# A change to a kernel

A Trainium2 kernel in raw Bass. Each change is traced through the code before it is run; then its result is given, and at the end why.

## The inputs

The reference program's inputs, by name, type and shape:

~~~text
L0_attn_x: float32 [2, 4096, 512]
L0_attn_Wk: float32 [512, 512]
L0_attn_Wr: float32 [512, 512]
L0_attn_Wo: float32 [512, 512]
L0_attn_time_decay: float32 [512]
L0_attn_time_first: float32 [512]
L0_ffn_gamma1: float32 [512]
L0_ffn_Wq: float32 [512, 512]
L0_ffn_bq: float32 [512]
L0_ffn_Wdown: float32 [512, 64]
L0_ffn_bdown: float32 [64]
L0_ffn_Wup: float32 [64, 1024]
L0_ffn_bup: float32 [1024]
L0_ffn_Wo: float32 [512, 512]
L0_ffn_bo: float32 [512]
L0_ffn_gamma2: float32 [512]
L0_ffn_Wg: float32 [512, 8]
L0_ffn_bg: float32 [8]
L0_ffn_We: float32 [8, 512, 512]
~~~

## The kernel

This version passes the check below. Parts that the changes do not touch are left out, as marked.

~~~python
from contextlib import ExitStack
import numpy as np
import concourse.bass as bass
from concourse import mybir
P = 128
B, L, C = 2, 4096, 512
T = 256
SUB = T // P
NT = B * L // T
CB = C // P
H, HD = 16, 32
LAT = 64
E = 8
G = 32
NJ = T // G
# ... lines 16 to 25 stand in the diff
F32, F16, I32 = mybir.dt.float32, mybir.dt.float16, mybir.dt.int32
RMAX = bass.bass_isa.ReduceOp.max
class Tile:
    def __init__(self, n, par, chunk):
# ... lines 30 to 34 left out
class Steps:
    def __init__(self, sem, unit=1, **counts):
        self.sem, self.unit, self.first, self.total = sem, unit, {}, 0
        for step, count in counts.items():
            self.first[step] = (self.total, count)
            self.total += count
    def done(self, tile, step, k=-1):
        first, count = self.first[step]
        assert k < count
        k = k % count
        return self.sem, tile.n * (self.total * self.unit) + (first + k + 1) * self.unit
# ... lines 46 to 48 left out
IX = {name: n for n, name in enumerate(FIRST)}
BQ, BD, BU = 8, 9, 10
O_, C_, Q_, K_ = 8, 9, 10, 11
# ... lines 52 to 64 left out
ATT_USES = ([("T", 0), ("T", 1), ("D", 0), ("Q", 0), ("Q", 1), ("K", 0), ("K", 1), ("V", 0), ("V", 1),
# ... lines 66 to 68 left out
ATT_RING = 4
ATT_BANK = {use: n % ATT_RING for n, use in enumerate(ATT_USES)}
TURNED_M = ATT_BANK["M", 7]
def att_before(use):
# ... lines 73 to 76 left out
    for m in range(len(ATT_USES) - 1, -1, -1):
        if ATT_BANK[ATT_USES[m]] == ATT_BANK[use]:
            return ATT_USES[m], True
PE_ORDER = [
    ("mix_turn", 0), ("moe", 0), ("moe", 1), ("att_turn", 0), ("mix_k", 0), ("att_latent", 0), ("att_q", 0),
    ("moe", 2), ("att_up", 0), ("mix_v", 0), ("moe", 3), ("moe", 4), ("moe", 5), ("att_max", 0), ("att_max", 1),
    ("att_max", 2), ("att_max", 3), ("moe", 6), ("att_m", 0), ("moe", 7), ("moe", 8), ("att_scores", 0),
    ("att_scores", 1), ("moe", 9), ("att_probs", 0), ("att_scores", 2), ("att_probs", 1), ("att_scores", 3),
    ("att_probs", 2), ("att_scores", 4), ("moe", 10), ("att_probs", 3), ("att_scores", 5), ("att_probs", 4),
    ("moe", 11), ("att_scores", 6), ("att_probs", 5), ("att_scores", 7), ("att_probs", 6), ("att_probs", 7),
    ("moe", 12), ("moe", 13), ("att_project", 0), ("moe", 14), ("moe", 15), ("att_turn2", 0), ("mix_project", 0),
    ("att_gate", 0),
# ... lines 89 to 95 stand in the diff
    ("att_probs", 3), ("att_probs", 4), ("mix_sum", 1), ("mix_value", 1), ("moe", 10), ("att_probs", 5), ("moe", 11),
    ("att_probs", 6), ("att_probs", 7), ("att_back", 0), ("mix_scan", 1), ("mix_rec", 2), ("moe", 12), ("moe", 13),
    ("att_project", 0), ("mix_rec", 3), ("mix_gate", 1), ("moe", 14), ("mix_split", 1), ("pre_stats", 0), ("moe", 15),
    ("pre_norm", 0), ("att_turn2", 0), ("mix_project", 0),
# ... lines 100 to 106 stand in the diff
    ("att_back", 0), ("moe", 12), ("moe", 13), ("moe", 14), ("moe", 15), ("att_square", 0), ("mix_num", 1),
# ... lines 108 to 115 stand in the diff
]
def build(nc, x, wk, wr, wo1, decay, first, gamma1, wq, bq, wdown, bdown, wup, bup, wo2, bo, gamma2,
          wg, bg, we, ident_in, kmask_in, qmask_in, out):
    with ExitStack() as ctx:
        def sb(name, shape, dt=F32):
            return ctx.enter_context(nc.sbuf_tensor(name, shape, dt))
        def sem(name):
            return ctx.enter_context(nc.semaphore(name))
        ctx.enter_context(nc.allow_non_contiguous_dma(reason="short columns of constants"))
        bank = [ctx.enter_context(nc.psum_tensor(f"bank{n}", [P, 512], F32)) for n in range(8)]
        moe_bank, mix_bank, att_bank = bank[0:2], bank[2:4], bank[4:8]
        w16 = {name: sb(f"w_{name}", [P, 2, CB, C], F16) for name in BIG}
        w16["d"] = sb("w_d", [P, 2, CB, 2 * LAT], F16)
        w16["g"] = sb("w_g", [P, 2, CB, E], F16)
        w16["u"] = sb("w_u", [P, 2, 2 * C], F16)
        ident = sb("ident", [P, P])
# ... lines 132 to 138 stand in the diff
        scl = sb("scl", [P, NW, CB])
        col = sb("col", [P, 24])
        ee = sb("ee", [P, SUB, E])
        half4 = sb("half4", [P, 2, SUB])
# ... lines 143 to 149 stand in the diff
        k32 = xk[:, :].rearrange("p (b t) -> p b t", b=CB)
        v32 = sb("v32", [P, CB, T])
        xo16 = sb("xo16", [P, 2, CB, T], F16)
        wkv = sb("wkv", [P, 3, HF, T + 1])
        e1, e2, ev, zz = (sb(n, [P, HF, T]) for n in ("e1", "e2", "ev", "zz"))
# ... lines 155 to 158 left out
        x2 = sb("x2", [P, SUB, C])
        hrow = sb("hrow", [P, SUB * C])
        h_rows = hrow[:, :].rearrange("p (s c) -> p s c", s=SUB)
        on = hrow[:, :].rearrange("p (g d) -> p g d", d=HD)
        ht = sb("ht", [P, 1024])
        ht16 = ht[:, :].bitcast(F16).rearrange("p (l b t) -> p l b t", l=2, b=CB)
        ot32 = ht[:, :].rearrange("p (b t) -> p b t", b=CB)
        c32, c16 = sb("c32", [P, T]), sb("c16", [P, T], F16)
        t32 = sb("t32", [P, 2, T])
# ... lines 168 to 176 stand in the diff
        var2, rs2, nb2 = sb("var2", [P, 2, SUB]), sb("rs2", [P, 2, SUB]), sb("nb2", [P, 2, SUB])
        ve3, rs3 = sb("ve3", [P, SUB]), sb("rs3", [P, SUB])
        msq = sb("msq", [P, SUB])
        gl, gmx, gsum = sb("gl", [P, SUB, E]), sb("gmx", [P, SUB]), sb("gsum", [P, SUB])
        gates = sb("gates", [P, SUB, E])
        h2t = sb("h2t", [P, 2, CB, T], F16)
        acc = sb("acc", [P, SUB, C])
        def grouped(split16, half_):
            return split16[:, half_, :, :].rearrange("p b t -> p (b t)").rearrange("p (g b j) -> p g b j", g=G, b=CB)
# ... lines 186 to 189 left out
        for name, after in zip(BIG[2:], BIG[3:]):
# ... lines 191 to 212 left out
        x_in = Steps(sem("x_in"), 16, x=1)
        res_in = Steps(sem("res_in"), 16, x=1)
        stack_in = Steps(sem("stack_in"), 16, qk=16)
        m_in = Steps(sem("m_in"), 16, m=2)
        stored = Steps(sem("stored"), 16, out=1)
        mix_pe = Steps(sem("mix_pe"), T=2, K=2, V=2, O=2)
        mix_act = Steps(sem("mix_act"), x_hi=2, k=2, v=2, ra_0=2, rb_0=2, e1_0=1, e2_0=1, r_0=1, th_0=1, o_hi_0=1,
# ... lines 220 to 223 left out
        pre_dve = Steps(sem("pre_dve"), stats=2, idle=1, aggr=2, shift=1)
        pre_act = Steps(sem("pre_act"), norm=2)
        pre_pool = Steps(sem("pre_pool"), eps=1, rstd=1)
        mix_dve = Steps(sem("mix_dve"), x_lo=2,
# ... lines 228 to 240 stand in the diff
        def mix_reader(use, k):
            return {"T": (mix_dve, "x_lo", k), "K": (mix_act, "k", k), "V": (mix_act, "v", k),
                    "O": (mix_dve, "x1", k)}[use]
# ... lines 244 to 250 stand in the diff
            def iteration(i, par, chunk):
                flat = isinstance(i, int)
                tiles = {}
                if not flat or i + 1 < NT:
# ... lines 255 to 259 left out
                if not flat or 2 <= i:
                    tiles["moe"] = Tile(i - 2, par, chunk - 1)
# ... lines 262 to 283 left out
        def _(sp):
# ... lines 285 to 296 left out
            for f in range(4):
                sp.dma_start(bkcol[f * HD:(f + 1) * HD, :], bup_v[0, f]).then_inc(const_in, 16)
                sp.dma_start(bvcol[f * HD:(f + 1) * HD, :], bup_v[1, f]).then_inc(const_in, 16)
# ... lines 300 to 324 left out
            def att_up(t, _):
                for src, dst, name, first in ((qo16, qs, "q", (0, 1)), (k16, ks, "k", ())):
                    rest = 2 if first else 1
                    for f in range(4):
                        for n in first:
                            if f == 0 and n == 0:
                                sp.wait_ge(*att_act.done(t, name))
                            sp.dma_start(dst[n * HD:(n + 1) * HD, :, f, :],
                                         grouped(src, 0)[f * HD:(f + 1) * HD].rearrange("p g b j -> p g (b j)")).then_inc(stack_in.sem, 16)
                    sp.wait_ge(*att_pool.done(t, f"{name}_lo"))
                    for f in range(4):
                        sp.dma_start(dst[rest * HD:(rest + 1) * HD, :, f, :],
                                     grouped(src, 1)[f * HD:(f + 1) * HD].rearrange("p g b j -> p g (b j)")).then_inc(stack_in.sem, 16)
# ... lines 338 to 348 left out
        def _(pool):
# ... lines 350 to 352 left out
            pool.wait_ge(set_dve, MAXES)
# ... lines 354 to 358 left out
            def pre_stats(t, _):
                pool.wait_ge(*pre_dve.done(t, "aggr"))
                nc.gpsimd.tensor_tensor(ve1[:, :], mv1[:, :, 1], eps_ln[:, :], ALU.add).then_inc(pre_pool.sem, 1)
                pool.wait_ge(*pre_pool.done(t, "eps"))
                nc.gpsimd.tensor_tensor(rs1[:, :], ve1[:, :], half, ALU.pow).then_inc(pre_pool.sem, 1)
            def mix_sum(t, h):
                pool.wait_ge(*mix_dve.done(t, f"zv_{h}"))
                nc.gpsimd.tensor_tensor(zz[:, :, :], wkv[:, 2, :, 0:T], zz[:, :, :], ALU.add).then_inc(mix_pool.sem, 1)
            def mix_num(t, h):
                pool.wait_ge(*mix_dve.done(t, f"a_{h}"))
                nc.gpsimd.tensor_tensor(ev[:, :, :], wkv[:, 1, :, 0:T], ev[:, :, :], ALU.add).then_inc(mix_pool.sem, 1)
            def att_stats(t, _):
                pool.wait_ge(*att_dve.done(t, "var"))
                nc.gpsimd.tensor_tensor(rs2[:, :, :], var2[:, :, :], half4[:, :, :], ALU.pow).then_inc(att_pool.sem, 1)
            def att_rest(t, _):
                for s in range(SUB):
                    pool.wait_ge(*att_act.done(t, "xn", s))
                    nc.gpsimd.tensor_tensor(x2[:, s, :], x2[:, s, :], bo_row[:, :], ALU.add).then_inc(att_pool.sem, 1)
            def lo_half(t, step, dst):
                for b in range(CB):
                    pool.wait_ge(*att_act.done(t, step, 2 * b + 1))
                    nc.gpsimd.tensor_tensor(grouped(dst, 1)[:, :, b, :], t32[:, b % 2, :].rearrange("p (g j) -> p g j", g=G),
                                            grouped(dst, 0)[:, :, b, :], ALU.subtract).then_inc(att_pool.sem, 1)
            def att_q(t, _):
# ... lines 383 to 388 stand in the diff
                pool.wait_ge(*att_pool.done(t, "rms", 0))
                nc.gpsimd.tensor_tensor(rs3[:, :], ve3[:, :], half, ALU.pow).then_inc(att_pool.sem, 1)
            def moe_acc(t, _):
                if t.back(1):
                    pool.wait_ge(*stored.done(t.back(1), "out"))
                else:
                    pool.wait_ge(lo_done, len(SPLITS))
# ... lines 396 to 402 stand in the diff
            act.wait_ge(const_in, 16 * CONSTS)
            nc.scalar.activation(ecol[:, :], wcol[:, :], ACT.Exp).then_inc(set_act, 1)
            def split_block(n):
# ... lines 406 to 413 left out
                nc.scalar.activation(w16_block(name, 0, b), turned(n) if name in TURNED else f32_block(name, b), ACT.Copy,
                                     scale=scl[:, IX[name], b:b + 1]).then_inc(hi_done, 1)
# ... lines 416 to 420 left out
            act.wait_ge(set_dve, SCALES)
# ... lines 422 to 440 left out
            def mix_v(t, _):
# ... lines 442 to 445 left out
            def mix_exp(t, h):
                act.wait_ge(*mix_dve.done(t, f"dd_{h}"))
                for c in range(HF):
                    nc.scalar.activation(e1[:, c, :], e2[:, c, :], ACT.Relu, bias=ecol[:, HF * h + c:HF * h + c + 1]).then_inc(mix_act.sem, 1)
# ... lines 450 to 454 left out
                nc.scalar.activation(e1[:, :, :], e1[:, :, :], ACT.Exp, scale=-1.0).then_inc(mix_act.sem, 1)
                act.wait_ge(*mix_act.done(t, f"rb_{h}"))
                nc.scalar.activation(e2[:, :, :], e2[:, :, :], ACT.Exp, scale=-1.0).then_inc(mix_act.sem, 1)
                nc.scalar.activation(zz[:, :, :], zz[:, :, :], ACT.Exp).then_inc(mix_act.sem, 1)
            def mix_num(t, h):
                act.wait_ge(*mix_dve.done(t, f"a_{h}"))
                nc.scalar.activation(e1[:, :, :], v32[:, HF * h:HF * h + HF, :], ACT.Tanh, scale=0.5).then_inc(mix_act.sem, 1)
# ... lines 462 to 465 left out
            def att_norm(t, _):
                act.wait_ge(*att_dve.done(t, "shift"))
                if t.back(1):
                    act.wait_ge(*att_pe.done(t.back(1), "T21"))
                for s in range(SUB):
                    nc.scalar.activation(h_rows[:, s, :], x1[t.par][:, s, :], ACT.Identity, bias=nb2[:, 1, s:s + 1], scale=rs2[:, 1, s:s + 1])\
                        .then_inc(att_act.sem, 1)
            def att_rest(t, _):
                if t.back(1):
                    act.wait_ge(*acc_pool.done(t.back(1), "acc"))
                for s in range(SUB):
                    nc.scalar.activation(x2[:, s, :], x1[t.par][:, s, :], ACT.Identity, bias=nb2[:, 0, s:s + 1], scale=rs2[:, 0, s:s + 1])\
                        .then_inc(att_act.sem, 1)
            def att_turn(t, _):
                for b in range(2):
                    act.wait_ge(*att_pe.done(t, f"T{b}"))
                    nc.scalar.activation(ht16[:, 0, 2 * b:2 * b + 2, :], att_bank[ATT_BANK["T", b]][:, :], ACT.Copy, scale=XS)\
                        .then_inc(att_act.sem, 1)
            def att_latent(t, _):
                act.wait_ge(*att_pe.done(t, "D0"))
                nc.scalar.activation(c32[:, :], att_bank[ATT_BANK["D", 0]][:, 0:T], ACT.Identity, bias=bds[:, 0:1], scale=colof["c"])\
                    .then_inc(att_act.sem, 1)
                act.wait_ge(*att_act.done(t, "c", 0))
                nc.scalar.activation(c16[:, :], c32[:, :], ACT.Copy).then_inc(att_act.sem, 1)
            def att_q(t, _):
                heads(t, "Q", "q", qo16, colof["q"], bqs, "q_lo", None)
            def heads(t, use, step, dst, scale, bias, lo, before):
                for b in range(CB):
                    act.wait_ge(*att_pe.done(t, f"{use}{b // 2}"))
                    if b >= 2:
                        act.wait_ge(*att_pool.done(t, lo, b - 2))
                    elif before:
                        act.wait_ge(*att_pool.done(t, before, b + 2))
                    nc.scalar.activation(t32[:, b % 2, :], att_bank[ATT_BANK[use, b // 2]][:, (b % 2) * T:(b % 2) * T + T],
                                         ACT.Identity, bias=bias[:, b:b + 1], scale=scale).then_inc(att_act.sem, 1)
                    act.wait_ge(*att_act.done(t, step, 2 * b))
                    nc.scalar.activation(grouped(dst, 0)[:, :, b, :], t32[:, b % 2, :].rearrange("p (g j) -> p g j", g=G), ACT.Copy)\
                        .then_inc(att_act.sem, 1)
            def att_up(t, _):
                heads(t, "K", "k", k16, colof["kk"], bks, "k_lo", "q_lo")
                if t.back(1):
                    act.wait_ge(*att_dve.done(t.back(1), "ot_lo"))
# ... lines 508 to 525 stand in the diff
                    act.wait_ge(*att_dve.done(t, "x2", s))
                    nc.scalar.activation(h_rows[:, s, :], x2[:, s, :], ACT.Square, scale=float(C) ** -0.5,
                                         accum_out=msq[:, s:s + 1]).then_inc(att_act.sem, 1)
            def att_norm2(t, _):
                act.wait_ge(*att_pool.done(t, "rms"))
                for s in range(SUB):
                    nc.scalar.activation(h_rows[:, s, :], x2[:, s, :], ACT.Copy, scale=rs3[:, s:s + 1]).then_inc(att_act.sem, 1)
            def att_turn2(t, _):
# ... lines 534 to 537 left out
                for b in range(2):
                    act.wait_ge(*att_pe.done(t, f"T2{b}"))
                    nc.scalar.activation(h2t[:, 0, 2 * b:2 * b + 2, :], att_bank[ATT_BANK["T2", b]][:, :], ACT.Copy, scale=XS)\
                        .then_inc(att_act.sem, 1)
            def moe_gate(t, _):
                act.wait_ge(*gate_dve.done(t, "gsub"))
                nc.scalar.activation(gl[:, :, :], gl[:, :, :], ACT.Exp).then_inc(gate_act.sem, 1)
# ... lines 545 to 551 stand in the diff
            count = [0]
            def link(ins):
                count[0] += 1
                ins.then_inc(set_dve, 1)
                dve.wait_ge(set_dve, count[0])
            def mark(ins):
                count[0] += 1
                ins.then_inc(set_dve, 1)
            V = nc.vector
# ... lines 561 to 566 stand in the diff
            link(V.memset(carry[1][:, 1:3, :], 0.0))
            assert count[0] == MAX_DONE
            def largest(name):
                dve.wait_ge(weight_in[name], 16 * len(home[name]))
                b = 0
                for part in home[name]:
                    mark(V.tensor_reduce(mx[:, IX[name], b:b + part.shape[1]], part, AX, ALU.max, apply_absolute_value=True))
# ... lines 574 to 609 left out
            def p(n):
                n = IX[n] if isinstance(n, str) else n
                return pw2[:, n:n + 1]
            def i_(n):
                return inv[:, n:n + 1]
            def scale_weights(names):
# ... lines 616 to 618 left out
                for name in names:
                    if name in GAMMA_OF:
                        mark(V.tensor_tensor(scl[:, IX[name], :], scl[:, IX[name], :], gam[:, GAMMA_OF[name], :], ALU.mult))
            scale_weights(FIRST)
            def product(dst, a, b, factor):
                mark(V.tensor_scalar(dst, a, b, factor, ALU.mult, ALU.mult))
            def times(dst, a, factor):
                mark(V.tensor_scalar(dst, a, factor, None, ALU.mult))
            times(colof["k"], p("k"), 2.0 ** -25)
            times(colof["v"], p("r"), 2.0 ** -25)
            product(colof["o"], p(O_), p("o1"), 2.0 ** -28)
            times(colof["o_hi"], i_(O_), 2.0 ** 13)
# ... lines 631 to 639 stand in the diff
            times(colof["t2"], i_(K_), 2.0 ** 11)
            times(colof["t3"], i_(C_), 2.0 ** 14)
            dve.wait_ge(set_dve, count[0])
# ... lines 643 to 648 stand in the diff
            assert count[0] == SCALES, count[0]
            def split_block(n):
                name, b = SPLITS[n]
                dve.wait_ge(hi_done, n + 1)
                V.scalar_tensor_tensor(out=w16_block(name, 1, b), in0=turned(n) if name in TURNED else f32_block(name, b),
                                       scalar=scl[:, IX[name], b:b + 1], in1=w16_block(name, 0, b),
                                       op0=ALU.mult, op1=ALU.subtract).then_inc(lo_done, 1)
# ... lines 656 to 677 left out
            def lo(out_, in_, scale, hi):
                return V.scalar_tensor_tensor(out=out_, in0=in_, scalar=scale, in1=hi, op0=ALU.mult, op1=ALU.subtract)
            def pre_stats(t, _):
# ... lines 681 to 687 left out
            def pre_norm(t, _):
                dve.wait_ge(*pre_pool.done(t, "rstd"))
                V.scalar_tensor_tensor(out=nb1[:, :], in0=mv1[:, :, 0], scalar=-1.0, in1=rs1[:, :], op0=ALU.mult, op1=ALU.mult)\
                    .then_inc(pre_dve.sem, 1)
            def mix_turn(t, _):
                for b in range(2):
                    dve.wait_ge(*mix_act.done(t, "x_hi", b))
                    lo(xo16[:, 1, 2 * b:2 * b + 2, :], mix_bank[b][:, :], XS, xo16[:, 0, 2 * b:2 * b + 2, :]).then_inc(mix_dve.sem, 1)
            def mix_decay(t, h):
                V.tensor_copy(wkv[:, :, :, 0], carry[t.par][:, :, HF * h:HF * h + HF]).then_inc(mix_dve.sem, 1)
# ... lines 698 to 711 left out
            def mix_sum(t, h):
# ... lines 713 to 721 left out
            def mix_scan(t, h):
# ... lines 723 to 725 left out
                V.tensor_copy(carry[t.par][:, :, HF * h:HF * h + HF], wkv[:, :, :, T]).then_inc(mix_dve.sem, 1)
# ... lines 727 to 730 left out
            def mix_gate(t, h):
                dve.wait_ge(*mix_pool.done(t, f"num_{h}"))
                dve.wait_ge(*mix_dve.done(t, f"rec_{h}"))
                V.tensor_tensor(ev[:, :, :], ev[:, :, :], zz[:, :, :], ALU.mult).then_inc(mix_dve.sem, 1)
                dve.wait_ge(*mix_dve.done(t, f"y_{h}"))
                dve.wait_ge(*mix_act.done(t, f"th_{h}"))
                V.scalar_tensor_tensor(out=ev[:, :, :], in0=e1[:, :, :], scalar=1.0, in1=ev[:, :, :],
                                       op0=ALU.add, op1=ALU.mult).then_inc(mix_dve.sem, 1)
# ... lines 739 to 742 left out
            def mix_project(t, _):
                dve.wait_ge(*res_in.done(t, "x"))
                for s in range(SUB):
                    dve.wait_ge(*mix_pe.done(t, "O", s))
                    V.scalar_tensor_tensor(out=x1[t.par][:, s, :], in0=mix_bank[s][:, :], scalar=colof["o"],
                                           in1=x1[t.par][:, s, :], op0=ALU.mult, op1=ALU.add).then_inc(mix_dve.sem, 1)
            def att_stats(t, _):
# ... lines 750 to 758 left out
                V.tensor_scalar(var2[:, 0, :], mv2[:, :, 1], LN_EPS, None, ALU.add).then_inc(att_dve.sem, 1)
                V.tensor_scalar(var2[:, 1, :], mv2[:, :, 1], 1.0 + RMS_EPS, LN_EPS * RMS_EPS, ALU.mult, ALU.add).then_inc(att_dve.sem, 1)
            def att_norm(t, _):
                dve.wait_ge(*att_pool.done(t, "rstd"))
# ... lines 763 to 765 left out
            def att_turn(t, _):
                for b in range(2):
                    dve.wait_ge(*att_act.done(t, "h_hi", b))
                    lo(ht16[:, 1, 2 * b:2 * b + 2, :], att_bank[ATT_BANK["T", b]][:, :], XS, ht16[:, 0, 2 * b:2 * b + 2, :])\
                        .then_inc(att_dve.sem, 1)
            def att_latent(t, _):
                dve.wait_ge(*att_act.done(t, "c"))
                V.tensor_tensor(c16[LAT:2 * LAT, :], c32[LAT:2 * LAT, :], c16[LAT:2 * LAT, :], ALU.subtract).then_inc(att_dve.sem, 1)
            def att_stack(t, _):
                dve.wait_ge(*att_act.done(t, "k"))
                for f in range(4):
                    for n in (0, 2):
                        V.tensor_copy(ks[n * HD:(n + 1) * HD, :, f, :],
# ... lines 779 to 785 stand in the diff
                    V.tensor_reduce(mcol[:, 4 * k:4 * k + 4], att_bank[ATT_BANK["M", k]][:, :].rearrange("p (g x) -> p g x", g=4),
                                    AX, ALU.max).then_inc(att_dve.sem, 1)
            def att_m(t, _):
                turned_m = att_bank[TURNED_M][0:G, 0:P]
                dve.wait_ge(*att_pe.done(t, "MT0"))
                V.tensor_scalar(m16[:, 0, :], turned_m, -2.0 ** -14, None, ALU.mult).then_inc(att_dve.sem, 1)
# ... lines 792 to 809 stand in the diff
                    dve.wait_ge(*att_pe.done(t, f"O{s}"))
                    dve.wait_ge(*att_pool.done(t, "xb", s))
                    V.scalar_tensor_tensor(out=x2[:, s, :], in0=att_bank[ATT_BANK["O", s]][:, :], scalar=colof["x2"],
                                           in1=x2[:, s, :], op0=ALU.mult, op1=ALU.add).then_inc(att_dve.sem, 1)
            def att_turn2(t, _):
                for b in range(2):
                    dve.wait_ge(*att_act.done(t, "h2_hi", b))
                    lo(h2t[:, 1, 2 * b:2 * b + 2, :], att_bank[ATT_BANK["T2", b]][:, :], XS, h2t[:, 0, 2 * b:2 * b + 2, :])\
                        .then_inc(att_dve.sem, 1)
            def moe_gate(t, _):
                def bcast(a):
                    return a[:, :].unsqueeze(2).to_broadcast([P, SUB, E])
                dve.wait_ge(*att_pe.done(t, "G0"))
                V.scalar_tensor_tensor(out=gl[:, :, :].rearrange("p s e -> p (s e)"), in0=att_bank[ATT_BANK["G", 0]][:, 0:SUB * E],
                                       scalar=colof["g"], in1=bg_row[:, :, :].rearrange("p s e -> p (s e)"),
                                       op0=ALU.mult, op1=ALU.add).then_inc(gate_dve.sem, 1)
                dve.wait_ge(*gate_dve.done(t, "gl"))
                V.tensor_reduce(gmx[:, :], gl[:, :, :], AX, ALU.max).then_inc(gate_dve.sem, 1)
                dve.wait_ge(*gate_dve.done(t, "gmax"))
                V.tensor_tensor(gl[:, :, :], gl[:, :, :], bcast(gmx), ALU.subtract).then_inc(gate_dve.sem, 1)
                dve.wait_ge(*gate_act.done(t, "ge"))
                V.tensor_reduce(gsum[:, :], gl[:, :, :], AX, ALU.add).then_inc(gate_dve.sem, 1)
# ... lines 832 to 834 left out
                V.tensor_tensor(gl[:, :, :], gl[:, :, :], bcast(gmx), ALU.mult).then_inc(gate_dve.sem, 1)
                dve.wait_ge(*gate_dve.done(t, "gmul"))
                V.tensor_tensor(gates[:, :, :], gl[:, :, :], ee[:, :, :], ALU.mult).then_inc(gate_dve.sem, 1)
            def moe(t, u):
# ... lines 839 to 842 left out
                if u >= SUB:
                    dve.wait_ge(*moe_dve.done(t, "u", u - SUB))
                dve.wait_ge(*moe_pe.done(t, "u", u))
                V.scalar_tensor_tensor(out=acc[:, s, :], in0=moe_bank[u % 2][:, :], scalar=gates[:, s, e:e + 1],
# ... lines 847 to 853 stand in the diff
        @block.tensor
        def _(pe):
            PASSES = ((0, 0), (1, 0), (0, 1))
            def product(dst, blocks):
                last = len(blocks) * len(PASSES) - 1
                n = 0
                for left, right in blocks:
                    for a, b in PASSES:
                        ins = nc.tensor.matmul(dst, left(a), right(b), start=(n == 0), stop=(n == last))
                        n += 1
                return ins
            def split_block(n):
# ... lines 866 to 870 left out
                for r in range(CB):
                    ins = nc.tensor.transpose(turned(n)[:, r * P:(r + 1) * P], f32_block(name, r)[:, b * P:(b + 1) * P], ident[:, :])
                ins.then_inc(turn_done, 1)
# ... lines 874 to 880 left out
            def turn(rows_, banks, steps, sem_, waits):
                for b in range(2):
                    waits(b)
                    for c in range(2):
                        for s in range(SUB):
                            ins = nc.tensor.transpose(banks[b][:, c * T + s * P:c * T + (s + 1) * P],
                                                      rows_[:, s, (2 * b + c) * P:(2 * b + c + 1) * P], ident[:, :])
                    ins.then_inc(sem_, 1)
# ... lines 889 to 911 left out
            def mix_in(t, use, name):
                for b in range(2):
                    mix_free(t, use, b)
                    for c in range(2):
                        ins = channel(mix_bank[b][:, c * T:(c + 1) * T], name, 2 * b + c, xo16)
# ... lines 917 to 922 left out
            def mix_v(t, _):
# ... lines 924 to 931 left out
            def att_turn(t, _):
                pe.wait_ge(*att_act.done(t, "h"))
                turn(h_rows, [att_bank[ATT_BANK["T", b]] for b in range(2)], att_pe, att_pe.sem, lambda b: att_free(t, "T", b))
            def att_latent(t, _):
# ... lines 936 to 939 left out
                channel(att_bank[ATT_BANK["D", 0]][:, 0:T], "d", 0, ht16).then_inc(att_pe.sem, 1)
            def att_q(t, _):
                for b in range(2):
                    att_free(t, "Q", b)
                    for c in range(2):
                        ins = channel(att_bank[ATT_BANK["Q", b]][:, c * T:(c + 1) * T], "q", 2 * b + c, ht16)
                    ins.then_inc(att_pe.sem, 1)
            def att_up(t, _):
                pe.wait_ge(*att_dve.done(t, "c_lo"))
                for n, use in enumerate("KV"):
                    for b in range(2):
                        att_free(t, use, b)
                        for c in range(2):
                            blk = n * CB + 2 * b + c
                            for a in range(2):
                                ins = nc.tensor.matmul(att_bank[ATT_BANK[use, b]][:, c * T:(c + 1) * T],
                                                       w16["u"][:, a, blk * P:(blk + 1) * P], c16[:, :], start=(a == 0), stop=(a == 1))
                        ins.then_inc(att_pe.sem, 1)
            def group(stacked, n_rows, g):
                return stacked[0:n_rows, g, :, :].rearrange("p f x -> p (f x)")
            def att_max(t, n):
# ... lines 961 to 965 left out
                for k in range(2 * n, 2 * n + 2):
                    att_free(t, "M", k)
                    for n in range(4):
                        ins = nc.tensor.matmul(att_bank[ATT_BANK["M", k]][:, n * P:(n + 1) * P],
                                               group(qs, SCAN_ROWS, 4 * k + n), group(ks, SCAN_ROWS, 4 * k + n), start=True, stop=True)
                    ins.then_inc(att_pe.sem, 1)
            def att_m(t, _):
                pe.wait_ge(*att_dve.done(t, "smax"))
                nc.tensor.transpose(att_bank[TURNED_M][0:G, 0:P], mcol[:, :], ident[:, :]).then_inc(att_pe.sem, 1)
            def att_scores(t, k):
                if k == 0:
                    pe.wait_ge(*m_in.done(t, "m"))
                att_free(t, "S", k)
                for n in range(4):
                    ins = nc.tensor.matmul(att_bank[ATT_BANK["S", k]][:, n * P:(n + 1) * P],
                                           group(ks, SCAN_ROWS + 2, 4 * k + n), group(qs, SCAN_ROWS + 2, 4 * k + n), start=True, stop=True)
# ... lines 982 to 993 stand in the diff
                for s in range(SUB):
                    att_free(t, "O", s)
                    token(att_bank[ATT_BANK["O", s]][:, :], "o2", s, qo16).then_inc(att_pe.sem, 1)
            def att_turn2(t, _):
                pe.wait_ge(*att_act.done(t, "h2"))
                turn(h_rows, [att_bank[ATT_BANK["T2", b]] for b in range(2)], att_pe, att_pe.sem, lambda b: att_free(t, "T2", b))
            def att_gate(t, _):
                pe.wait_ge(*att_dve.done(t, "h2_lo"))
                att_free(t, "G", 0)
                for s in range(SUB):
                    ins = token(att_bank[ATT_BANK["G", 0]][:, s * E:(s + 1) * E], "g", s, h2t)
                ins.then_inc(att_pe.sem, 1)
            def moe(t, u):
# ... lines 1007 to 1012 left out
                token(moe_bank[u % 2][:, :], f"e{u // SUB}", u % SUB, h2t).then_inc(moe_pe.sem, 1)
            pipeline(pe, PE_ORDER, {"mix_turn": mix_turn, "mix_k": mix_k, "mix_v": mix_v, "mix_project": mix_project,
                          "att_turn": att_turn, "att_latent": att_latent, "att_q": att_q, "att_up": att_up, "att_max": att_max, "att_m": att_m, "att_scores": att_scores, "att_probs": att_probs,
# ... lines 1016 to 1024 stand in the diff
    j = np.arange(H * T) % NJ
    same = (j[None, :] == np.arange(NJ)[:, None]).astype(np.float16)
    km = same * np.float16(2.0 ** 15)
    qm = (1 - same) * np.float16(-65504.0)
    km = np.concatenate([km, np.full((2, H * T), 2.0 ** 14, np.float16)])
    return np.ascontiguousarray(km), np.ascontiguousarray(qm)
_INS = ["attn_x", "attn_Wk", "attn_Wr", "attn_Wo", "attn_time_decay", "attn_time_first", "ffn_gamma1",
        "ffn_Wq", "ffn_bq", "ffn_Wdown", "ffn_bdown", "ffn_Wup", "ffn_bup", "ffn_Wo", "ffn_bo",
        "ffn_gamma2", "ffn_Wg", "ffn_bg", "ffn_We"]
# ... lines 1034 to 1040 stand in the diff
    args = [nc.dram_tensor(n, a.shape, mybir.dt.from_np(a.dtype), kind="ExternalInput").ap() for n, a in arrays.items()]
    out = nc.dram_tensor("result", (B, L, C), F32, kind="ExternalOutput").ap()
    build(nc, *args, out)
    r = run_bass_kernel_spmd(nc, [arrays], core_ids=[0])
    return r.results[0]["result"]
~~~

## The check

Each version is built for the chip and then run in the instruction-level simulator with its race detector on. The run must end, and the outputs must be finite and agree with the reference within bounds. A version can fail by a data race, a semaphore race, a deadlock, NaN or inf, wrong values, a read of memory that it has not written, or a refusal by the build. The simulator fills memory that was never written with NaN and refuses most reads of bytes that still belong to an earlier tile. The race detector takes semaphore waits and drains, with what follows from them, as order. Queue order serves between TensorE's matmuls and transposes, except in the row-tile case below; on another engine it does not order a compute instruction's write after an earlier compute instruction's read, whatever the distance. It also counts as data races, when nothing orders them, two engines on one PSUM bank and 32-partition quadrant, reads included; two matmuls from different row tiles of one tiling mode into one bank and quadrant; and two Pool instructions in which different Q7 cores both read or both write the same 16 partitions, the cores being counted from each operand's start partition. A wait on an engine's compute instruction covers its earlier compute instructions. Most reads of SBUF or PSUM bytes last written under another tensor's name are refused, padding included.

## Change 1, to the kernel above

~~~diff
--- before.py
+++ after.py
@@ -16,10 +16,13 @@
 HF = CB // 2
 F = H // CB
 XS = 2048.0
+PS = 4096.0
+OT = 8.0
 NEG_INF = -1e38
 ZMAX = 64.0
 LN_EPS, RMS_EPS = 1e-5, 1e-6
 SCAN_ROWS = 3 * HD + NJ
+VW = 2 * HD + 2
 ALU = mybir.AluOpType
 ACT = mybir.ActivationFunctionType
 AX = mybir.AxisListType.X
@@ -89,7 +92,7 @@
 ]
 DVE_ORDER = [
     ("att_stats", 0), ("att_norm", 0), ("mix_turn", 0), ("moe_gate", 0), ("att_turn", 0), ("moe", 0), ("moe", 1),
-    ("att_latent", 0), ("moe", 2), ("mix_decay", 0), ("att_stack", 0), ("att_vt", 0), ("moe", 3), ("mix_sum", 0),
+    ("att_latent", 0), ("moe", 2), ("mix_decay", 0), ("att_stack", 0), ("att_vt", 0), ("att_vlo", 0), ("moe", 3), ("mix_sum", 0),
     ("moe", 4), ("mix_value", 0), ("att_max", 0), ("att_max", 1), ("att_max", 2), ("att_max", 3), ("moe", 5),
     ("att_m", 0), ("moe", 6), ("mix_scan", 0), ("mix_rec", 0), ("moe", 7), ("mix_rec", 1), ("mix_gate", 0),
     ("moe", 8), ("att_probs", 0), ("mix_split", 0), ("att_probs", 1), ("mix_decay", 1), ("att_probs", 2), ("moe", 9),
@@ -100,7 +103,7 @@
 ]
 ACT_ORDER = [
     ("mix_turn", 0), ("att_norm", 0), ("moe_gate", 0), ("moe", 0), ("att_turn", 0), ("moe", 1), ("mix_k", 0),
-    ("moe", 2), ("moe", 3), ("att_latent", 0), ("att_q", 0), ("att_up", 0), ("mix_v", 0), ("mix_exp", 0), ("moe", 4),
+    ("moe", 2), ("moe", 3), ("att_latent", 0), ("att_q", 0), ("att_up", 0), ("att_vt", 0), ("mix_v", 0), ("mix_exp", 0), ("moe", 4),
     ("moe", 5), ("moe", 6), ("moe", 7), ("att_rest", 0), ("att_scores", 0), ("att_scores", 1), ("moe", 8),
     ("mix_num", 0), ("mix_split", 0), ("moe", 9), ("att_scores", 2), ("att_scores", 3), ("att_scores", 4),
     ("mix_exp", 1), ("att_scores", 5), ("moe", 10), ("att_scores", 6), ("att_scores", 7), ("moe", 11),
@@ -108,8 +111,9 @@
     ("att_norm2", 0), ("mix_split", 1), ("att_turn2", 0), ("pre_norm", 0),
 ]
 POOL_ORDER = [
-    ("att_stats", 0), ("moe_acc", 0), ("att_q", 0), ("att_up", 0), ("mix_sum", 0), ("mix_num", 0), ("mix_sum", 1),
-    ("att_rest", 0), ("mix_num", 1), ("att_square", 0), ("moe", 15), ("pre_stats", 0),
+    ("att_stats", 0), ("moe_acc", 0), ("att_q", 0), ("att_up", 0), ("mix_sum", 0), ("mix_num", 0), ("att_rest", 0), ("att_scores", 0), ("att_scores", 1), ("att_scores", 2), ("att_scores", 3), ("att_scores", 4), ("att_scores", 5),
+    ("mix_sum", 1),("att_scores", 6), ("att_scores", 7),
+    ("mix_num", 1), ("att_square", 0), ("moe", 15), ("pre_stats", 0),
 ]
 SP_ORDER = [
     ("mix_k", 0), ("att_up", 0), ("att_m", 0), ("pre_load", 0), ("moe_store", 0),
@@ -132,7 +136,7 @@
         wcol, ecol, ucol = sb("wcol", [P, CB]), sb("ecol", [P, CB]), sb("ucol", [P, CB])
         gam = sb("gam", [P, 2, CB])
         bqcol, bkcol, bvcol, bdcol = sb("bqcol", [P, CB]), sb("bkcol", [P, CB]), sb("bvcol", [P, CB]), sb("bdcol", [P, 1])
-        bqs, bks, bds = sb("bqs", [P, CB]), sb("bks", [P, CB]), sb("bds", [P, 1])
+        bqs, bks, bvs, bds = sb("bqs", [P, CB]), sb("bks", [P, CB]), sb("bvs", [P, CB]), sb("bds", [P, 1])
         bo_row, bg_row = sb("bo_row", [P, C]), sb("bg_row", [P, SUB, E])
         mx = sb("mx", [P, NW, CB])
         bound, pw2, inv = sb("bound", [P, NW + 4]), sb("pw2", [P, NW]), sb("inv", [P, NW])
@@ -143,7 +147,7 @@
         half = half4[:, 0, :]
         eps_ln, eps_rms, idle = sb("eps_ln", [P, SUB]), sb("eps_rms", [P, SUB]), sb("idle", [P, 1])
         ones4 = sb("ones4", [P, CB])
-        names = ["k", "v", "o", "o_hi", "c", "q", "kk", "vv", "soft", "ot_hi", "x2", "g", "t0", "t1", "t2", "t3", "t4"]
+        names = ["k", "v", "o", "o_hi", "c", "q", "kk", "soft", "x2", "g", "t0", "t1", "t2", "t3", "t4"]
         colof = {name: col[:, n:n + 1] for n, name in enumerate(names)}
         xk = sb("xk", [P, 1024])
         xk_rows = xk[:, :].rearrange("p (s c) -> p s c", s=SUB)
@@ -168,9 +172,12 @@
         qo16 = sb("qo16", [P, 2, CB, T], F16)
         k16 = sb("k16", [P, 2, CB, T], F16)
         va32 = ht[:, :].rearrange("p (g b j) -> p g b j", g=G, b=CB)
-        vp = sb("vp", [P, G, HD + 1])
+        vt32 = on
+        vp = sb("vp", [P, G, VW], F16)
         qs, ks = sb("qs", [P, G, F, CB * NJ], F16), sb("ks", [P, G, F, CB * NJ], F16)
         pr = sb("pr", [P, 2, 4 * P])
+        pr16 = sb("pr16", [P, 2, 2, 4 * P], F16)
+        plog = sb("plog", [P, 1])
         mcol, m16 = sb("mcol", [P, G]), sb("m16", [G, 2, P], F16)
         rden = sb("rden", [P, G])
         st2, mv2 = sb("st2", [P, SUB, 6]), sb("mv2", [P, SUB, 2])
@@ -228,13 +235,13 @@
                         **{f"{s}_{h}": c for h in (0, 1) for s, c in wkv_steps}, x1=2)
         mix_pool = Steps(sem("mix_pool"), **{f"{s}_{h}": c for h in (0, 1) for s, c in wkv_pool})
         att_pe = Steps(sem("att_pe"), **{step: 1 for n, k in ATT_USES for step in ([f"{n}{k}"] + ["MT0"] * (f"{n}{k}" == "M7"))})
-        att_act = Steps(sem("att_act"), h=2, h_hi=2, c=2, q=8, k=8, v=4, xn=2, ex=8, ot_hi=2, sq=2,
+        att_act = Steps(sem("att_act"), h=2, h_hi=2, c=2, q=8, k=8, v=4, v_hi=1, xn=2, ex=16, ot_hi=2, sq=2,
                         h2=2, h2_hi=2)
         att_dve = Steps(sem("att_dve"), stats=2, idle=1, aggr=2, var=2, shift=2, h_lo=2, c_lo=1, stack=8,
-                        vt=1, smax=8, m_hi=1, m_lo=1, norm=16, ot=1, ot_lo=2, x2=2, h2_lo=2)
+                        vt=1, v_lo=1, smax=8, m_hi=1, m_lo=1, norm=24, ot=1, ot_lo=2, x2=2, h2_lo=2)
         gate_dve = Steps(sem("gate_dve"), gl=1, gmax=1, gsub=1, gsum=1, grec=1, gmul=1, gates=1)
         gate_act = Steps(sem("gate_act"), ge=1)
-        att_pool = Steps(sem("att_pool"), rstd=1, q_lo=4, k_lo=4, xb=2, rms=2)
+        att_pool = Steps(sem("att_pool"), rstd=1, q_lo=4, k_lo=4, xb=2, p_lo=8, rms=2)
         acc_pool = Steps(sem("acc_pool"), acc=2)
         moe_pe = Steps(sem("moe_pe"), u=2 * E)
         moe_dve = Steps(sem("moe_dve"), u=2 * E)
@@ -244,7 +251,7 @@
         def att_reader(use, k):
             return {"T": (att_dve, "h_lo", k), "D": (att_act, "c", 0), "Q": (att_act, "q", 4 * k + 2),
                     "K": (att_act, "k", 4 * k + 2), "V": (att_act, "v", 2 * k + 1),
-                    "M": (att_dve, "m_lo", 0) if k == 7 else (att_dve, "smax", k), "S": (att_act, "ex", k), "PV": (att_dve, "norm", 2 * k + 1),
+                    "M": (att_dve, "m_lo", 0) if k == 7 else (att_dve, "smax", k), "S": (att_act, "ex", 2 * k + 1), "PV": (att_dve, "norm", 3 * k + 1),
                     "O": (att_dve, "x2", k), "T2": (att_dve, "h2_lo", k),
                     "G": (gate_dve, "gl", 0)}[use]
         def pipeline(eng, order, steps, split=None, between=None):
@@ -383,6 +390,11 @@
                 lo_half(t, "q", qo16)
             def att_up(t, _):
                 lo_half(t, "k", k16)
+            def att_scores(t, k):
+                pool.wait_ge(*att_act.done(t, "ex", 2 * k + 1))
+                if k >= 2:
+                    pool.wait_ge(*att_pe.done(t, f"PV{k - 2}"))
+                nc.gpsimd.tensor_tensor(pr16[:, 1, k % 2, :], pr[:, k % 2, :], pr16[:, 0, k % 2, :], ALU.subtract).then_inc(att_pool.sem, 1)
             def att_square(t, _):
                 pool.wait_ge(*att_act.done(t, "sq"))
                 nc.gpsimd.tensor_tensor(ve3[:, :], msq[:, :], eps_rms[:, :], ALU.add).then_inc(att_pool.sem, 1)
@@ -396,7 +408,7 @@
                 for s in range(SUB):
                     nc.gpsimd.tensor_tensor(acc[:, s, :], x1[t.par][:, s, :], x2[:, s, :], ALU.add).then_inc(acc_pool.sem, 1)
             pipeline(pool, POOL_ORDER, {"pre_stats": pre_stats, "mix_sum": mix_sum, "mix_num": mix_num, "att_stats": att_stats,
-                            "att_rest": att_rest, "att_q": att_q, "att_up": att_up, "att_square": att_square,
+                            "att_rest": att_rest, "att_q": att_q, "att_up": att_up, "att_scores": att_scores, "att_square": att_square,
                             "moe_acc": moe_acc}, split)
         @block.scalar
         def _(act):
@@ -508,18 +520,23 @@
                 for b in range(CB):
                     act.wait_ge(*att_pe.done(t, f"V{b // 2}"))
                     nc.scalar.activation(va32[:, :, b, :], att_bank[ATT_BANK["V", b // 2]][:, (b % 2) * T:(b % 2) * T + T]
-                                         .rearrange("p (g j) -> p g j", g=G), ACT.Identity, bias=bvcol[:, b:b + 1], scale=colof["vv"])\
+                                         .rearrange("p (g j) -> p g j", g=G), ACT.Identity, bias=bvs[:, b:b + 1], scale=colof["kk"])\
                         .then_inc(att_act.sem, 1)
             def att_scores(t, k):
                 act.wait_ge(*att_pe.done(t, f"S{k}"))
                 if k >= 2:
                     act.wait_ge(*att_pe.done(t, f"PV{k - 2}"))
-                nc.scalar.activation(pr[:, k % 2, :], att_bank[ATT_BANK["S", k]][:, :], ACT.Exp, scale=colof["soft"])\
+                nc.scalar.activation(pr[:, k % 2, :], att_bank[ATT_BANK["S", k]][:, :], ACT.Exp, bias=plog[:, 0:1], scale=colof["soft"])\
                     .then_inc(att_act.sem, 1)
+                nc.scalar.activation(pr16[:, 0, k % 2, :], att_bank[ATT_BANK["S", k]][:, :], ACT.Exp, bias=plog[:, 0:1], scale=colof["soft"])\
+                    .then_inc(att_act.sem, 1)
+            def att_vt(t, _):
+                act.wait_ge(*att_dve.done(t, "vt"))
+                nc.scalar.activation(vp[:, :, 0:HD], vt32, ACT.Copy).then_inc(att_act.sem, 1)
             def att_back(t, _):
                 act.wait_ge(*att_dve.done(t, "ot"))
                 for h in range(2):
-                    nc.scalar.activation(qo16[:, 0, HF * h:HF * h + HF, :], ot32[:, HF * h:HF * h + HF, :], ACT.Copy, scale=colof["ot_hi"])\
+                    nc.scalar.activation(qo16[:, 0, HF * h:HF * h + HF, :], ot32[:, HF * h:HF * h + HF, :], ACT.Copy, scale=OT)\
                         .then_inc(att_act.sem, 1)
             def att_square(t, _):
                 for s in range(SUB):
@@ -545,7 +562,7 @@
             pipeline(act, ACT_ORDER, {"pre_norm": pre_norm, "att_norm": att_norm, "att_rest": att_rest, "att_norm2": att_norm2, "mix_turn": mix_turn, "mix_k": mix_k, "mix_v": mix_v, "mix_exp": mix_exp,
                            "mix_num": mix_num, "mix_split": mix_split, "att_turn": att_turn,
                            "att_latent": att_latent, "att_q": att_q, "att_up": att_up,
-                           "att_scores": att_scores, "att_back": att_back, "att_square": att_square,
+                           "att_scores": att_scores, "att_vt": att_vt, "att_back": att_back, "att_square": att_square,
                            "att_turn2": att_turn2, "moe_gate": moe_gate}, split)
         @block.vector
         def _(dve):
@@ -561,6 +578,8 @@
             mark(V.memset(mx[:, :, :], 0.0))
             mark(V.memset(ones4[:, :], 1.0))
             mark(V.memset(vp[:, :, HD], 1.0))
+            mark(V.memset(vp[:, :, VW - 1], 0.0))
+            mark(V.memset(plog[:, :], float(np.log(PS))))
             mark(V.memset(carry[0][:, 0, :], NEG_INF))
             mark(V.memset(carry[1][:, 0, :], NEG_INF))
             mark(V.memset(carry[0][:, 1:3, :], 0.0))
@@ -631,9 +650,7 @@
             product(colof["c"], i_(C_), p("d"), 2.0 ** -11)
             product(colof["q"], i_(Q_), p("q"), 2.0 ** -14)
             product(colof["t0"], p(C_), p("u"), 2.0 ** -17)
-            product(colof["vv"], p(C_), p("u"), 2.0 ** -28)
             product(colof["soft"], p(Q_), p(K_), 2.0 ** -22 * float(HD) ** -0.5)
-            times(colof["ot_hi"], i_(K_), 2.0 ** 14)
             product(colof["x2"], p(K_), p("o2"), 2.0 ** -28)
             times(colof["g"], p("g"), 2.0 ** -25)
             times(colof["t1"], i_(Q_), 2.0 ** 11)
@@ -643,6 +660,7 @@
             mark(V.tensor_tensor(colof["kk"], colof["t0"], i_(K_), ALU.mult))
             mark(V.tensor_scalar(bqs[:, :], bqcol[:, :], colof["t1"], None, ALU.mult))
             mark(V.tensor_scalar(bks[:, :], bkcol[:, :], colof["t2"], None, ALU.mult))
+            mark(V.tensor_scalar(bvs[:, :], bvcol[:, :], colof["t2"], None, ALU.mult))
             mark(V.tensor_scalar(bds[:, :], bdcol[:, :], colof["t3"], None, ALU.mult))
             dve.wait_ge(set_act, 1)
             link(V.tensor_scalar(wcol[:, :], ecol[:, :], -1.0, None, ALU.mult))
@@ -779,7 +797,10 @@
                                       grouped(k16, 0)[f * HD:(f + 1) * HD].rearrange("p g b j -> p g (b j)")).then_inc(att_dve.sem, 1)
             def att_vt(t, _):
                 dve.wait_ge(*att_act.done(t, "v"))
-                V.transpose(vp[:, :, 0:HD], va32[:, :, :, :].rearrange("p g b j -> p g (b j)")).then_inc(att_dve.sem, 1)
+                V.transpose(vt32, va32[:, :, :, :].rearrange("p g b j -> p g (b j)")).then_inc(att_dve.sem, 1)
+            def att_vlo(t, _):
+                dve.wait_ge(*att_act.done(t, "v_hi"))
+                V.tensor_tensor(vp[:, :, HD + 1:2 * HD + 1], vt32, vp[:, :, 0:HD], ALU.subtract).then_inc(att_dve.sem, 1)
             def att_max(t, n):
                 for k in range(2 * n, 2 * n + 2):
                     dve.wait_ge(*att_pe.done(t, f"M{k}"))
@@ -792,18 +813,19 @@
                 dve.wait_ge(*att_dve.done(t, "m_hi"))
                 lo(m16[:, 1, :], turned_m, -2.0 ** -14, m16[:, 0, :]).then_inc(att_dve.sem, 1)
             def att_probs(t, k):
-                pv = att_bank[ATT_BANK["PV", k]][:, 0:4 * (HD + 1)].rearrange("p (g d) -> p g d", g=4)
+                pv = att_bank[ATT_BANK["PV", k]][:, 0:4 * VW].rearrange("p (g d) -> p g d", g=4)
+                og = on[:, 4 * k:4 * k + 4, :]
                 dve.wait_ge(*att_pe.done(t, f"PV{k}"))
                 V.reciprocal(rden[:, 4 * k:4 * k + 4], pv[:, :, HD]).then_inc(att_dve.sem, 1)
-                dve.wait_ge(*att_dve.done(t, "norm", 2 * k))
-                V.tensor_tensor(on[:, 4 * k:4 * k + 4, :], pv[:, :, 0:HD],
-                                rden[:, 4 * k:4 * k + 4].unsqueeze(2).to_broadcast([P, 4, HD]), ALU.mult).then_inc(att_dve.sem, 1)
+                V.tensor_reduce(og, pv.rearrange("p g (l d) -> p g d l", l=2)[:, :, 0:HD, :], AX, ALU.add).then_inc(att_dve.sem, 1)
+                dve.wait_ge(*att_dve.done(t, "norm", 3 * k + 1))
+                V.tensor_tensor(og, og, rden[:, 4 * k:4 * k + 4].unsqueeze(2).to_broadcast([P, 4, HD]), ALU.mult).then_inc(att_dve.sem, 1)
             def att_back(t, _):
                 dve.wait_ge(*att_dve.done(t, "norm"))
                 V.transpose(ot32.rearrange("p b (g j) -> p g b j", g=G), on[:, :, :].rearrange("p g (b j) -> p g b j", b=CB)).then_inc(att_dve.sem, 1)
                 for h in range(2):
                     dve.wait_ge(*att_act.done(t, "ot_hi", h))
-                    lo(qo16[:, 1, HF * h:HF * h + HF, :], ot32[:, HF * h:HF * h + HF, :], colof["ot_hi"],
+                    lo(qo16[:, 1, HF * h:HF * h + HF, :], ot32[:, HF * h:HF * h + HF, :], OT,
                        qo16[:, 0, HF * h:HF * h + HF, :]).then_inc(att_dve.sem, 1)
             def att_project(t, _):
                 for s in range(SUB):
@@ -847,7 +869,7 @@
                                        in1=acc[:, s, :], op0=ALU.mult, op1=ALU.add).then_inc(moe_dve.sem, 1)
             pipeline(dve, DVE_ORDER, {"pre_stats": pre_stats, "pre_norm": pre_norm, "mix_turn": mix_turn, "mix_decay": mix_decay, "mix_sum": mix_sum, "mix_value": mix_value, "mix_scan": mix_scan, "mix_rec": mix_rec, "mix_gate": mix_gate, "mix_split": mix_split,
                            "mix_project": mix_project, "att_stats": att_stats, "att_norm": att_norm,
-                           "att_turn": att_turn, "att_latent": att_latent, "att_stack": att_stack, "att_vt": att_vt, "att_max": att_max,
+                           "att_turn": att_turn, "att_latent": att_latent, "att_stack": att_stack, "att_vt": att_vt, "att_vlo": att_vlo, "att_max": att_max,
                            "att_m": att_m, "att_probs": att_probs, "att_back": att_back,
                            "att_project": att_project, "att_turn2": att_turn2,
                            "moe_gate": moe_gate, "moe": moe}, split)
@@ -982,12 +1004,14 @@
                 ins.then_inc(att_pe.sem, 1)
             def att_probs(t, k):
                 if k == 0:
-                    pe.wait_ge(*att_dve.done(t, "vt"))
+                    pe.wait_ge(*att_dve.done(t, "v_lo"))
                 att_free(t, "PV", k)
-                pe.wait_ge(*att_act.done(t, "ex", k))
+                pe.wait_ge(*att_pool.done(t, "p_lo", k))
                 for n in range(4):
-                    ins = nc.tensor.matmul(att_bank[ATT_BANK["PV", k]][:, n * (HD + 1):(n + 1) * (HD + 1)],
-                                           pr[:, k % 2, n * P:(n + 1) * P], vp[:, 4 * k + n, :], start=True, stop=True)
+                    pv = att_bank[ATT_BANK["PV", k]][:, n * VW:(n + 1) * VW]
+                    nc.tensor.matmul(pv, pr16[:, 0, k % 2, n * P:(n + 1) * P], vp[:, 4 * k + n, 0:VW], start=True, stop=False)
+                    ins = nc.tensor.matmul(pv[:, 0:HD + 1], pr16[:, 1, k % 2, n * P:(n + 1) * P], vp[:, 4 * k + n, 0:HD + 1],
+                                           start=False, stop=True)
                 ins.then_inc(att_pe.sem, 1)
             def att_project(t, _):
                 pe.wait_ge(*att_dve.done(t, "ot_lo"))
@@ -1016,9 +1040,9 @@
                           "att_project": att_project, "att_turn2": att_turn2,
                           "att_gate": att_gate, "moe": moe}, split)
 CONSTS = 1 + 5 + 8 + 2 + 1 + SUB
-MAX_DONE = 7
+MAX_DONE = 9
 MAXES = MAX_DONE + 5 + 7 + 3 + 1
-SCALES = MAXES + 10 + 8 + 3 + 12 + 3 + 4 + 1
+SCALES = MAXES + 10 + 8 + 3 + 12 + 3 + 4
 EXPERT_MAXES = SCALES + E + 1 + E + 1
 SET_DVE = EXPERT_MAXES + 3 + 2 * E + SUB
 def masks():
@@ -1034,7 +1058,7 @@
 def kernel(**inputs):
     import concourse.bacc as bacc
     from concourse.bass_utils import run_bass_kernel_spmd
-    nc = bacc.Bacc("TRN2", target_bir_lowering=False, num_devices=1)
+    nc = bacc.Bacc("TRN2", target_bir_lowering=False, num_devices=1, dynamic_dma_scratch_size=2048)
     arrays = {f"in_{n}": np.ascontiguousarray(inputs[f"L0_{n}"]) for n in _INS}
     arrays["in_ident"] = np.eye(P, dtype=np.float32)
     arrays["in_kmask"], arrays["in_qmask"] = masks()
~~~

### Trace

1. Hunks in order.
 - Constants `PS`, `OT` and `VW = 66`.
 - DVE order gains `att_vlo`, and ACT order gains `att_vt` after `att_up`. Pool order moves `att_rest` forward and adds eight `att_scores`.
 - New `bvs`, and `col` loses `vv` and `ot_hi`.
 - `vt32 = on` (bytes of `hrow`), `vp` becomes F16 [P,32,66], and `pr16` and `plog` are new.
 - Step counts: v_hi=1, ex=16, v_lo=1, norm=24, p_lo=8. Readers of S and PV are re-indexed.
 - Pool `att_scores` computes the low half of the probabilities.
 - ACT: V is scaled by `kk`/`bvs`, there are two Exp per k, `att_vt` is new, and `att_back` uses `OT`.
 - DVE: memsets, `bvs`, transpose to `vt32`, `att_vlo`, and a three-instruction `att_probs`.
 - PE: two fp16 matmuls per group.
 - Count constants, and `dynamic_dma_scratch_size=2048`.

2. Set-up counts. Marks before `assert count[0] == MAX_DONE` grow by two (`vp[:, :, VW - 1]`, `plog`), so 7 becomes 9. Between MAXES and SCALES, `vv` and `ot_hi` go and `bvs` comes, net minus one, and the trailing `+ 1` is dropped. Both agree. `bvs` reads `colof["t2"]`, written before `dve.wait_ge(set_dve, count[0])`. `plog` precedes ACT's `act.wait_ge(set_dve, SCALES)`.

3. Does the step order match the issue order?
 - ACT: `att_up` (k, v), `att_vt` (v_hi), `att_rest` (xn), scores (ex), as in `v=4, v_hi=1, xn=2, ex=16`.
 - DVE: `att_stack`, `att_vt`, `att_vlo`, `att_max`, as in `stack, vt, v_lo, smax`.
 - Pool: `att_rest` (xb), eight scores, `att_square` (rms), as in `xb=2, p_lo=8, rms=2`. Moving `att_rest` forward is what makes this hold.
 For k=0 the S reader is ex index 1; for k=7 it is 15, the last of 16. The PV reader is norm 3k+1: 1 and 22, the latter within 24.

4. `vt32` shares bytes with `h_rows`. Could the transpose overwrite rows PE still reads? `att_vt` waits `att_act.done(t, "v")`. ACT's V follows PE's V0/V1, and a wait on those covers the earlier T transposes on PE. Next, `att_probs` writes `og` into the same bytes, which ACT `att_vt` and DVE `att_vlo` read. PE's PV0 waits `v_lo`, DVE waits `v_hi` before `v_lo`, and `att_probs` waits PV0. Both reads are finished, and the name `hrow` is the same.

5. `vp` across tiles: ACT rewrites columns 0..31 while PE may still read for the former tile. ACT's `att_up` waits `ot_lo` of `t.back(1)`, which follows `norm`, hence PV7. The closure is through `act.wait_ge(*att_dve.done(t.back(1), "ot_lo"))`. Columns: 0..31 high, 32 ones, 33..64 low, 65 zero. Every column is written before `v_lo`, the memsets being earlier DVE instructions.

6. `pr` and `pr16`. Slot k%2, k=0: ACT writes `pr` and `pr16` high, incrementing ex twice. Pool waits ex index 1 and writes the low half. PE waits p_lo 0, which follows both ex. At k=2 ACT waits PV0, which waited p_lo 0, so Pool's read of `pr` is finished too. At k=7 the wait is PV5. For k=0 and 1 of the next tile, ACT waits S0 on PE, issued after PV7, and a wait covers earlier instructions. Pool's write then follows ex. All Pool operands start at partition 0, so the Q7 core split agrees.

7. PSUM. Four groups of 66 fp32 make 264 columns, under 512. Matmul one starts over 66 columns; matmul two has `start=False` on columns 0..32 and comes directly after it, so their bits are set and it adds. The next n's start clears bits over the bank but not data, and no earlier group has a matmul left. `stop=True` names only 33 of the 66 columns. The Trainium skill's PSUM page says the last flag has no effect on hardware.

8. `att_probs`: `"p g (l d) -> p g d l"` with l=2, d=33, sliced to 32, adds column d and column 33+d: p·v_hi + p_lo·v_hi + p_hi·v_lo. Output is [P,4,32]. The denominator is column 32, holding high plus low sums. The product waits norm 3k+1, which covers the reciprocal at 3k and the reduce. It no longer reads PSUM, so freeing the bank at 3k+1 is sound. One PSUM input per DVE instruction holds: `tensor_reduce` has one, and the product has none.

9. Scales. K uses `kk` and `t2` = 2^11/p(K_), and V now matches. `OT` = 8 brings it to 2^14/p(K_), the old `ot_hi` scale, and `x2` still undoes 2^-28·p(K_)·p(o2). `PS` appears in numerator and denominator and cancels. exp ≤ 1 after the maximum is subtracted, so 4096 fits fp16, and masked entries give 0 in both halves. The attention output `ot32` stayed in range under the old `ot_hi`, 8 times the scale that V now has, so fp16 likely holds V.

10. Does ACT's new wait for `vt` lock? DVE reaches `att_vt` after `moe 2`, `mix_decay 0` and `att_stack`. `att_stack` needs k, already issued by ACT's `att_up`. `mix_decay` is partly left out; if it waited on ACT's `mix_v`, a cycle would form. The printed uses of `v32` are the tanh in `mix_num`, fed with the scale of r, so it has no visible reason to. PE reaches V0/V1 before `mix_v`. No cycle is printed.

11. Pool's new order: scores 0..5 come before `mix_sum 1`. DVE `mix_sum 1` comes after `att_probs 4`, needing p_lo 4, which Pool issues earlier. Score 5 needs ex 10 and 11, after ACT's `mix_exp 1`, whose `dd_1` comes before the later probs (`mix_decay 1` is before `att_probs 2`). `mix_exp 1` may need Pool's h=0 work, issued earlier. Scores 6 and 7 come after `mix_sum 1`; DVE reaches `mix_sum 1` before `att_probs 5`, and PE's PV5 has p_lo 5. DVE `mix_gate 1` needs `num_1`, issued by Pool after score 7, and PV7 needs nothing later. At the front, score 0 waits for `mix_num 0`, whose `a_0` DVE gives before `att_probs` 0. Progress holds.

12. `att_rest` earlier on Pool: it waits `xn`, and ACT's `att_rest` precedes `att_scores 0`. ACT waits `acc` of the former tile, and Pool's `moe_acc` is earlier in its order. This resolves.

13. Space: `vp` stays 4224 bytes (32·33·4 = 32·66·2), `pr16` adds 4096, and the scratch falls to 2048 from the 16 KiB carve-out. Pool's printed work issues no DMA that would use that scratch, though some Pool lines are left out.

14. Weighing: no fault is met in the printed lines. The riskiest new access is `vt32` over `hrow`, closed by `pe.wait_ge(*att_dve.done(t, "v_lo"))` before PV0. The remaining doubt is an unseen wait in `mix_decay` or the shortened scratch. The forecast is that it passes.

Verdict before the run: it passes the check (chance of passing: 80 in 100).

### Result

The version passed the check.

## Why change 1 passed

A near version deadlocked:

~~~text
DeadlockException: Deadlock detected!
simulate(): machine quiescent with 42 timeline(s) still parked — deadlock:
  core 0 I-1069: parked on SemWait { wait: SyncWait { sync_type: semaphore, id: 132, ant_name: Some("mix_dve"), wait_mode: sem_ge_imm, wait_value: Some(69), wait_reg: None }, receive_overhead_ns: 35 }
  core 0 I-124: parked on SemWait { wait: SyncWait { sync_type: semaphore, id: 132, ant_name: Some("mix_dve"), wait_mode: sem_ge_imm, wait_value: Some(64), wait_reg: None }, receive_overhead_ns: 0 }
[cut]
~~~

From that version to this one:

~~~diff
--- before.py
+++ after.py
@@ -112,6 +112,7 @@
 ]
 POOL_ORDER = [
-    ("att_stats", 0), ("moe_acc", 0), ("att_q", 0), ("att_up", 0), ("mix_sum", 0), ("mix_num", 0), ("mix_sum", 1),
-    ("att_rest", 0), ("att_scores", 0), ("att_scores", 1), ("att_scores", 2), ("att_scores", 3), ("att_scores", 4), ("att_scores", 5), ("att_scores", 6), ("att_scores", 7), ("mix_num", 1), ("att_square", 0), ("moe", 15), ("pre_stats", 0),
+    ("att_stats", 0), ("moe_acc", 0), ("att_q", 0), ("att_up", 0), ("mix_sum", 0), ("mix_num", 0), ("att_rest", 0), ("att_scores", 0), ("att_scores", 1), ("att_scores", 2), ("att_scores", 3), ("att_scores", 4), ("att_scores", 5),
+    ("mix_sum", 1),("att_scores", 6), ("att_scores", 7),
+    ("mix_num", 1), ("att_square", 0), ("moe", 15), ("pre_stats", 0),
 ]
 SP_ORDER = [
~~~

The easiest place to break is Pool's new share of the probability chain. PE's `att_probs` now has `pe.wait_ge(*att_pool.done(t, "p_lo", k))`, so Pool feeds PV0 to PV7 and, through them, DVE's `att_probs`. On DVE every printed h=1 step comes after `att_probs` 0 and 1, and `("mix_sum", 1), ("mix_value", 1)` after `att_probs` 4. Pool's `mix_sum` waits `mix_dve.done(t, f"zv_{h}")`.

The near version put `("mix_sum", 1)` ahead of all eight `att_scores`. Pool then waited for `zv_1`; DVE waited for PV0 ahead of its h=1 steps; PE waited for `p_lo` 0; Pool had not reached score 0. The message counts 42 parked timelines and is cut; the two printed are waits on `mix_dve`, at 69 and 64. It names neither engine; one is likely Pool's `zv_1` wait.

Here scores 0 to 5 stand before `("mix_sum", 1)`, so p_lo 0 to 4, all that DVE needs to reach `mix_sum` 1, come first. The rule is from the code: an engine issues its list in order, so a wait must not precede work that the wait depends on.

In the kernel before change 1, Pool also had `mix_sum` 1 early. There PE waited `att_act.done(t, "ex", k)`, so no probability passed through Pool.

The trace in hindsight. Step 11 decided it: it walked Pool's new order against DVE's and found scores 0 to 5 ahead of `mix_sum 1`. One slip stands in step 8: its first term should be p_hi·v_hi, not p·v_hi, since column d holds p_hi·v_hi + p_lo·v_hi; nothing later rests on it. Step 11 rested partly on left-out lines: that `dd_1` comes with `mix_decay 1`, that `mix_exp 1` needs at most Pool's h=0 work, and that `a_0` comes before `att_probs` 0. Step 10 guessed likewise about `mix_decay`, and step 13 left some Pool lines open about the scratch. The pass shows that no space refusal arises from these in the build and no deadlock in the simulator; it does not show which left-out line issues each step. The chip was not run.

To carry over. When a change makes Pool a link in a chain that PE and DVE wait on, walk Pool's whole order list against DVE's, and check that each Pool wait on a DVE step comes after the Pool steps that DVE needs to reach it.
